# A change to a kernel

A Trainium2 kernel in raw Bass. Each change is traced through the code before it is run; then its result is given, and at the end why.

## The inputs

From the reference program:

~~~python
kernel_name = 'mk_adj_preln_d4_adj_128_38d3dd'
~~~

The reference program's inputs, by name, type and shape:

~~~text
x: float32 [64, 256, 128]
adj: float32 [256, 256]
L0_gnn_b_lin: float32 [256]
L0_gnn_a: float32 [256]
L1_gnn_Wi: float32 [128, 128]
L1_gnn_bi: float32 [128]
L1_gnn_We: float32 [256, 1]
L1_gnn_be: float32 [1]
L1_gnn_Wn: float32 [256, 128]
L1_gnn_bn: float32 [128]
L1_gnn_Wm: float32 [256, 128]
L1_gnn_bm: float32 [128]
L2_gnn_q: float32 [128, 128]
L2_gnn_k: float32 [128, 128]
L2_gnn_v: float32 [128, 128]
L3_gnn_w3_w: float32 [128, 256]
L3_gnn_w3_b: float32 [128]
L3_gnn_u3_w: float32 [128, 128]
L3_gnn_u3_b: float32 [128]
L3_gnn_w4_w: float32 [128, 256]
L3_gnn_w4_b: float32 [128]
L3_gnn_w5_w: float32 [128, 256]
L3_gnn_w5_b: float32 [128]
L3_gnn_u5_w: float32 [128, 128]
L3_gnn_u5_b: float32 [128]
~~~

## The kernel

This version passes the check below. Parts that the changes do not touch are left out, as marked.

~~~python
from contextlib import ExitStack
import concourse.bass as bass
from concourse import mybir
F32 = mybir.dt.float32
ALU = mybir.AluOpType
ACT = mybir.ActivationFunctionType
AXIS = mybir.AxisListType
P = 128
N = 256
NB = N // P
E = 256
EC = E // P
NEG_SLOPE0 = 0.2
MASK_ALPHA1 = 0.005
LN_EPS = 1e-5
STEPS = 5
LOGIT_BOUND2 = 8.0
GROUPS = 4
ROWS = P // GROUPS
LOTS_B = EC * ROWS
LOTS = 2 * LOTS_B
RING = 12
BLOCKS = GROUPS * NB
SUMMED_EVERY = 8
SUMMED_AT = SUMMED_EVERY - 1
SIGNED_FROM = 11
def summed(t):
    return t % LOTS_B // EC % SUMMED_EVERY == SUMMED_AT
def has_lot(t):
    return not (summed(t) and t % EC)
LOT_NUMBER = [sum(has_lot(n) for n in range(t)) for t in range(LOTS + 1)]
SUMMED_LOTS = [t for t in range(0, LOTS, EC) if summed(t)]
ROUNDS = LOT_NUMBER[LOTS] // RING
SUMMED_NODES = N // SUMMED_EVERY
def ring_place(t):
    return LOT_NUMBER[t] % RING, LOT_NUMBER[t] // RING
def last_lot(y):
    return max(t for t in range(y * LOTS_B, (y + 1) * LOTS_B) if has_lot(t))
def signed_block(t):
    for k in SUMMED_LOTS:
        if 0 <= t - (k - SIGNED_FROM) < BLOCKS:
            return k, t - (k - SIGNED_FROM)
    return None
LEAD = 3
POST = (dict(score=5, exp=6, transpose=11, copy=12, aggregate=15, tanh=17, residual=18),
        dict(score=5, exp=6, transpose=14, copy=16, aggregate=22, tanh=24, residual=25))
PRE = (dict(stats=36, factors=38, norm=40, transpose=45, copy=47, project=56, evacuate=59),
       dict(stats=31, factors=33, norm=35, transpose=39, copy=42, project=47, evacuate=50))
LN1 = dict(stats=20, factors=22, norm=23, transpose=28, copy=29)
L1 = dict(shift=24, project=32, exp=34, elu=35, edge_terms=40, edge_copy=42, tanh=42, mask=45, halves=46, aggregate=49, agg_copy=52, receive=56, recv_exp=58, recv_elu=59, out=61, residual=63)
LN2 = dict(stats=64, factors=66, norm=68, transpose=70, copy=72)
L2 = dict(project=78, copy=81, scores=86, tanh=89, exp=90, mask=93, aggregate=103, residual=106)
LN3 = dict(stats=107, factors=109, norm=111, transpose=115, copy=118)
L3_FROM, L3_PERIOD, L3_FIRST_MESSAGE = 118, 25, 115
L3 = dict(message=0, copy=3, gates=5, reset=9, update=11, candidate=13, z_gate=15, tanh=16, state=19, transpose=21, out=22, back=23)
def layer3_lot(s, stage):
    return (L3_FROM + s * L3_PERIOD + L3[stage]) % LOTS
SRC_COLS = slice(2 * N - 4, 2 * N)
LOADS0, LOADS_REST = 3, 21
SETUP_REST = dict(vector_raw=12, transpose=14, vector_turned=20, product=24, vector_product=30, ready=34)
DVE_CONST_A_WIDE, DVE_CONST_ALL = 5, 9
DVE_REST_TURNED, DVE_REST_ALL = 6, 7
VECTOR_BLOCK, VECTOR_START, SCALAR_BLOCK, POOL_BLOCK, POOL_START, VECTOR_SUMMED, POOL_SIGNED = 2.67, 0.69, 3.57, 4.5, 0.1, 3.92, 5.3
AHEAD = 3
LARGEST = 3.4028234e38
def stage_costs():
    vector, scalar, pool = [0.0] * LOTS, [0.0] * LOTS, [0.0] * LOTS
    def put(costs, table, at, **stages):
        for name, cost in stages.items():
            book(costs, at + table[name], cost)
    def book(costs, t, cost):
        costs[t % LOTS] += cost / 2
        costs[(t - AHEAD) % LOTS] += cost / 2
    for h in range(2):
        half = h * LOTS_B
        put(vector, POST[h], half, score=7, transpose=1.5, residual=3.4)
        put(scalar, POST[h], half, exp=8, copy=3, tanh=5)
        put(vector, PRE[h], half, stats=7.0)
        put(scalar, PRE[h], half, norm=7.7, copy=2.7, evacuate=32)
        put(pool, PRE[h], half, factors=12)
        book(pool, half, 7)
    for ln in (LN1, LN2, LN3):
        put(vector, ln, 0, stats=12.5)
        put(scalar, ln, 0, norm=15.4, copy=4.8)
        put(pool, ln, 0, factors=12)
    put(pool, L1, 0, shift=13, halves=13)
    put(vector, L1, 0, elu=10, edge_copy=1.3, mask=12, agg_copy=6, recv_elu=10, residual=6)
    put(scalar, L1, 0, exp=5.7, edge_copy=4.8, tanh=14.2, agg_copy=4.8, recv_exp=5.7)
    put(vector, L2, 0, mask=11.4, residual=11.8)
    put(scalar, L2, 0, copy=9.6, tanh=9.6, exp=9.5)
    for s in range(STEPS):
        for stage, cost in dict(update=7, state=18, out=6 if s == STEPS - 1 else 0).items():
            book(vector, layer3_lot(s, stage), cost)
        for stage, cost in dict(copy=4.8, reset=5.7, z_gate=5.7, tanh=5.7, back=4.8 if s < STEPS - 1 else 0).items():
            book(scalar, layer3_lot(s, stage), cost)
    return vector, scalar, pool
def share_blocks():
    vector, scalar, pool = stage_costs()
    shares, v, s, q = [], 0.0, 0.0, 0.0
    for t in range(LOTS):
        def costs(share):
            d, g, a = share
            return (v + VECTOR_START * (1 + d % 2) + d * VECTOR_BLOCK, q + (POOL_START + g * POOL_BLOCK if g else 0.0), s + a * SCALAR_BLOCK)
# ... lines 104 to 119 left out
SHARES = share_blocks()
VECTOR, POOL, SCALAR = range(3)
def lots_by(engine, t):
    place = ring_place(t)[0]
    having = [n for n in range(LOTS) if has_lot(n) and ring_place(n)[0] == place and SHARES[n][engine]]
    return sum(n < t for n in having), len(having)
def spare_blocks():
    spare = [0] * LOTS
    for h in range(2):
        for at in (POST[h]["transpose"], PRE[h]["stats"], PRE[h]["stats"]):
            spare[h * LOTS_B + at] += 1
    for ln in (LN1, LN2, LN3):
        spare[ln["stats"]] += 2
    for at in (L1["elu"], L1["recv_elu"], L2["residual"]):
        spare[at] += 1
    for s in range(STEPS):
        spare[layer3_lot(s, "state")] += 2
    return spare
SPARE_BLOCKS = spare_blocks()
# ... lines 139 to 151 left out
PIECES = [vector_pieces(t) for t in range(LOTS)]
def group_half(n):
    return divmod(n, NB)
def node(t, n):
    row = t % LOTS_B // EC
    g, half = group_half(n)
    return half * P + g * ROWS + row
def gnn_stack(nc, x, adj, L0_b, L0_a, L1_Wi, L1_bi, L1_We, L1_be, L1_Wn, L1_bn, L1_Wm, L1_bm, L2_q, L2_k, L2_v,
              L3_w3_w, L3_w3_b, L3_u3_w, L3_u3_b, L3_w4_w, L3_w4_b, L3_w5_w, L3_w5_b, L3_u5_w, L3_u5_b, out):
    BATCHES = x.shape[0]
    PAIRS = BATCHES // 2
# ... lines 163 to 165 left out
        def __init__(self, m):
            self.m = m
            self.has_main = m < PAIRS
            self.has_post = [1 <= m <= PAIRS, self.has_main]
            self.has_l12 = 1 <= m <= PAIRS
            self.has_l3 = m >= 2
            self.pre_next = m < PAIRS - 1
        def at(self, per_turn, more):
            return per_turn * self.m + more
    def need(eng, sem, value):
        if value > 0:
            eng.wait_ge(sem, value)
    def run_turns(eng, body):
        for m in range(PAIRS + 2):
            body(Turn(m))
    with ExitStack() as ctx:
        def sb(name, shape):
            return ctx.enter_context(nc.sbuf_tensor(name, shape, F32))
        def bank(name):
            return ctx.enter_context(nc.psum_tensor(name, [P, 512], F32))
        def sem(name):
            return ctx.enter_context(nc.semaphore(name))
# ... lines 188 to 190 left out
        A = sb("A", [P, NB, N])
        AT = sb("AT", [P, NB, N])
# ... lines 193 to 198 left out
        a_sign_raw = sb("a_sign_raw", [P, EC])
        b0_scaled = sb("b0_scaled", [P, EC])
        minus_b0 = sb("minus_b0", [P, EC])
        sigma = sb("sigma", [P, 1])
        sigma_b0 = sb("sigma_b0", [P, 1])
        sigma_limit = sb("sigma_limit", [P, 1])
        AT_scaled = sb("AT_scaled", [P, NB, N])
        lin_w = sb("lin_w", [P, P])
        maskT = sb("maskT", [P, NB, N])
        Wi = sb("Wi", [P, P])
        We = sb("We", [P, 2])
        be = sb("be", [P, 1])
        We_tgt_wide = sb("We_tgt_wide", [P, P])
        Wn = sb("Wn", [P, 2, P])
        Wm = sb("Wm", [P, 2, P])
        bm_half = sb("bm_half", [P, P])
        cols = sb("cols", [P, 7])
        bias3 = sb("bias3", [P, 3])
        Wv = sb("Wv", [P, P])
        turned = sb("turned", [P, 4, P])
        G = sb("G", [P, P])
        W345 = sb("W345", [P, 3, P])
        qT, kT, u3T, u5T_half = (turned[:, n, :] for n in range(4))
        X0 = sb("X0", [P, 2, NB, P])
        H0 = sb("H0", [P, 2, NB, P])
        H0T = sb("H0T", [P, 2, N])
        U = sb("U", [P, 2, EC, N])
# ... lines 226 to 231 left out
        W = sb("W", [P, 2, EC, N])
# ... lines 233 to 253 left out
        OUT = sb("OUT", [P, 4, P])
# ... lines 255 to 259 left out
        shift = sb("shift", [P, 3, 4])
        h1 = sb("h1", [P, 4, P])
        h1T = sb("h1T", [P, 2 * N])
        exp1 = sb("exp1", [P, 2 * N])
        xhT = sb("xhT", [P, 2 * N])
        xh = sb("xh", [P, 4, P])
        src_bias = sb("src_bias", [P, 4])
# ... lines 267 to 270 left out
        HV = sb("HV", [P, 4, P + 1])
# ... lines 272 to 286 left out
        S = [bank("S0"), bank("S1")]
        W_bank = [bank("W0"), bank("W1")]
# ... lines 289 to 313 left out
        edge_psum, src_ready, xh_ready, edge_tanh, edge_ready = (sem(n) for n in "edge_psum src_ready xh_ready edge_tanh edge_ready".split())
        agg1_psum, aggT_ready, selfT_ready = (sem(n) for n in "agg1_psum aggT_ready selfT_ready".split())
        x1_shifted, edge_halves = sem("x1_shifted"), sem("edge_halves")
        recv_psum, recv_exp, recv_min, recvT_ready = (sem(n) for n in "recv_psum recv_exp recv_min recvT_ready".split())
        out1_psum, x2_ready = sem("out1_psum"), sem("x2_ready")
        y_psum, yT_ready, hv_ready, logit_psum, tanh2_ready = (sem(n) for n in "y_psum yT_ready hv_ready logit_psum tanh2_ready".split())
        exp2_ready, weight2_ready, agg2_psum, inv2_ready, x3_ready = (sem(n) for n in "exp2_ready weight2_ready agg2_psum inv2_ready x3_ready".split())
# ... lines 321 to 325 left out
        def layer3_at(turn, t):
            pair = turn.m - 1 if t >= L3_FIRST_MESSAGE else turn.m - 2
            if t == L3_FIRST_MESSAGE:
                step, p = 0, L3["message"]
            else:
                step, p = divmod((t - L3_FROM) % LOTS, L3_PERIOD)
                if step == 0 and p == L3["message"]:
                    step = STEPS
            return pair, step, (p if 0 <= pair < PAIRS and step < STEPS else None)
        def layer3_parts(pair, s):
            if pair < PAIRS - 1 or s == 0:
                return [(slice(0, 2 * N), slice(0, 2 * NB), R0, R1, STEPS * pair + s + 1, (STEPS - 1) * pair + s)]
            return [(slice(y * N, (y + 1) * N), slice(y * NB, (y + 1) * NB), (R0, S[0])[y], (R1, S[1])[y],
                     STEPS * pair + 2 * s + y, (STEPS - 1) * pair + (2 * s - 2 + y if s > 1 else 1)) for y in range(2)]
        def rows(ap):
            return ap.rearrange("p (r d) -> p r d", d=P)
        block = ctx.enter_context(nc.Block())
        @block.sync
        def _(sp):
            def load(dst, src, done=loaded_rest):
                sp.dma_start(dst, src, allow_slow_non_contiguous=True).then_inc(done, 16)
            sp.sem_inc(out_stored, 16)
            sp.dma_start(X0[:, 0], x_rows[0]).then_inc(x_loaded, 16)
            load(A[:], adj.rearrange("(r p) j -> p r j", p=P), loaded)
            load(a_col[:], L0_a.rearrange("(c p) -> p c", p=P), loaded)
            load(b0_col[:], L0_b.rearrange("(c p) -> p c", p=P), loaded)
            load(Wi[:], L1_Wi)
            load(We[:], L1_We.rearrange("(c p) o -> p (c o)", p=P))
            load(be[:], L1_be.partition_broadcast(P))
            load(Wn[:], L1_Wn.rearrange("(c p) o -> p c o", p=P))
            load(Wm[:], L1_Wm.rearrange("(c p) o -> p c o", p=P))
            load(bm_half[:], L1_bm.partition_broadcast(P))
            for n, b in enumerate((L1_bi, L1_bn, L3_w3_b, L3_w4_b, L3_w5_b, L3_u3_b, L3_u5_b)):
                load(cols[:, n:n + 1], b.rearrange("(p o) -> p o", o=1))
            load(raw2[:, 0], L2_q)
            load(raw2[:, 1], L2_k)
            load(Wv[:], L2_v)
            for n, w in enumerate((L3_w3_w, L3_w4_w, L3_w5_w)):
                load(raw3[:, n], w)
            load(rawu[:, 0], L3_u3_w)
            load(rawu[:, 1], L3_u5_w)
            def body(turn):
# ... lines 368 to 381 left out
                if turn.has_l12:
                    sp.wait_ge(x3_ready, turn.at(1, 0))
                    sp.dma_start(X3_held[:], X3[:]).then_inc(x3_held, 16)
            run_turns(sp, body)
            sp.wait_ge(out_stored, 16 * (BATCHES + 1))
        @block.gpsimd
        def _(gp):
# ... lines 389 to 393 left out
            def factors(var_, minus_mean_, rstd_, shift_, width, sem_in, sem_rstd, sem_shift, value):
                gp.wait_ge(sem_in, value)
                gp.tensor_tensor(rstd_, var_, minus_half[:, 0:width], ALU.pow).then_inc(sem_rstd, 1)
                gp.wait_ge(sem_rstd, value)
                gp.tensor_tensor(shift_, minus_mean_, rstd_, ALU.mult).then_inc(sem_shift, 1)
            def pre(value):
                factors(var0[:], minus_mean0[:], rstd0[:], shift0[:], NB, pre_eps, pre_rstd, pre_shift, value)
            def norm(n, turn):
                factors(var[:, n], minus_mean[:, n], rstd[:, n], shift[:, n], 4, ln_eps[n], ln_rstd[n], ln_shift[n], turn.at(1, 0))
            def blocks(turn, t):
# ... lines 404 to 407 left out
                if p == 0:
                    gp.wait_ge(u_ready, turn.at(2, y + 1))
                    gp.wait_ge(w_ready, turn.at(2, y + 1))
                    gp.tensor_scalar(U_floor[:, y], U_signed[:, y], sigma_limit[:], None, ALU.min)
                    gp.tensor_scalar(U_ceiling[:, y], U_signed[:, y], sigma_limit[:], None, ALU.max).then_inc(clamps_ready, 1)
                if signed_block(t):
                    k, n = signed_block(t)
# ... lines 415 to 432 left out
            def layer1(t, turn):
                pair = turn.at(1, 0)
                if t == L1["shift"]:
                    if turn.m == 1:
                        gp.wait_ge(loaded_rest, 16 * LOADS_REST)
                        gp.wait_ge(dve_rest_const, DVE_REST_ALL)
                    need(gp, x2_ready, turn.at(1, -1))
                    gp.wait_ge(x1_ready, turn.at(2, 0))
                    gp.tensor_tensor(X1_shifted[:], X1[:], bm_half[:].unsqueeze(1).to_broadcast([P, 4, P]), ALU.add).then_inc(x1_shifted, 1)
                if t == L1["halves"]:
                    gp.wait_ge(edge_ready, pair)
                    gp.tensor_tensor(edge_sum[:].rearrange("p (y n) -> p y n", y=2), edge[:, :, 0], edge[:, :, 1], ALU.add).then_inc(edge_halves, 1)
            pre(1)
            def body(turn):
                for t in range(LOTS):
                    y, p = divmod(t, LOTS_B)
                    if turn.has_main:
                        blocks(turn, t)
                    if turn.has_l12:
                        layer1(t, turn)
                    if p == PRE[y]["factors"] and turn.has_main and (y == 0 or turn.pre_next):
                        pre(turn.at(2, y + 2))
                    for n, ln in enumerate((LN1, LN2, LN3)):
                        if t == ln["factors"] and turn.has_l12:
                            norm(n, turn)
            run_turns(gp, body)
        @block.vector
        def _(dve):
            def constant(ins, step, done=dve_const):
                ins.then_inc(done, 1)
                dve.wait_ge(done, step)
            def setup_layer0():
                constant(dve.memset(a_window[:], 0.0), 2)
                dve.wait_ge(loaded, 16 * LOADS0)
                dve.tensor_scalar(a_minus[:], a_col[:], -1.0, None, ALU.mult)
                constant(dve.tensor_scalar(a_sign_raw[:], a_col[:], 0.0, 2.0, ALU.is_ge, ALU.mult), 3)
# ... lines 469 to 479 left out
                dve.wait_ge(pe_const, 1)
                constant(dve.tensor_copy(AT[:], R0[:].rearrange("p (r i) -> p r i", r=NB)), 7)
                dve.wait_ge(pe_const, 2)
                dve.tensor_scalar(AT_scaled[:, 1], S[1][:, N:2 * N], -1.0, None, ALU.mult)
                constant(dve.tensor_copy(AT_scaled[:, 0], S[1][:, 0:N]), 8)
                constant(dve.tensor_copy(lin_w[:], R1[:, 0:P]), DVE_CONST_ALL)
            def setup_rest(t):
                if t == SETUP_REST["vector_raw"]:
                    dve.wait_ge(loaded_rest, 16 * LOADS_REST)
                    dve.memset(ones[:], 1.0)
                    dve.memset(HV[:, :, P:P + 1], 1.0)
                    dve.tensor_copy(We_tgt_wide[:], We[:, 1:2].to_broadcast([P, P]))
                    dve.tensor_scalar(bm_half[:], bm_half[:], 0.5, None, ALU.add)
                    dve.tensor_tensor(bias3[:, 0:2], cols[:, 2:4], cols[:, 5:6].to_broadcast([P, 2]), ALU.add)
                    constant(dve.tensor_tensor(bias3[:, 2:3], cols[:, 4:5], cols[:, 6:7], ALU.add), 1, dve_rest_const)
                    constant(dve.tensor_scalar(bias3[:, 0:2], bias3[:, 0:2], 0.5, None, ALU.mult), 2, dve_rest_const)
                    constant(dve.tensor_scalar(maskT_tmp, AT[:], 0.0, -0.5 * MASK_ALPHA1, ALU.not_equal, ALU.mult), 3, dve_rest_const)
                    constant(dve.tensor_scalar(maskT_tmp, maskT_tmp, 0.5 * MASK_ALPHA1, None, ALU.add), 4, dve_rest_const)
                    dve.scalar_tensor_tensor(maskT[:], AT[:], 0.5, maskT_tmp, ALU.mult, ALU.add)
                if t == SETUP_REST["vector_turned"]:
                    dve.wait_ge(pe_rest_const, 1)
                    dve.tensor_copy(turned[:, 0:3], R1[:, 0:3 * P].rearrange("p (n k) -> p n k", n=3))
                    dve.tensor_scalar(turned[:, 3], R1[:, 3 * P:4 * P], 0.5, None, ALU.mult)
                    constant(dve.tensor_copy(W345[:], R0[:, 0:3 * P].rearrange("p (n k) -> p n k", n=3)), 5, dve_rest_const)
                    constant(dve.tensor_tensor(W345[:, 0], W345[:, 0], W345[:, 1], ALU.subtract), DVE_REST_TURNED, dve_rest_const)
# ... lines 505 to 508 left out
            def start_lot(turn, t):
                pieces, at_once = PIECES[t]
                lot.update(turn=turn, t=t, pieces=pieces, done=0)
                place, rnd = ring_place(t)
                need(dve, freed[place], turn.at(ROUNDS, rnd))
                if t % LOTS_B == 0:
                    dve.wait_ge(w_ready, turn.at(2, t // LOTS_B + 1))
                while lot["done"] < at_once:
                    one_piece()
# ... lines 518 to 546 left out
            def finish_lot():
                while lot["done"] < len(lot["pieces"]):
                    one_piece()
            def pre(p, y, value):
                if p == PRE[1 - y]["stats"]:
                    dve.wait_ge(x_loaded, value * 16)
                    for r in range(NB):
                        last = dve.bn_stats(st0[:, r], X0[:, y, r])
                    last.then_inc(pre_stats, 1)
                    one_piece()
                    dve.wait_ge(pre_stats, value)
                    for r in range(NB):
                        last = dve.bn_aggr(mv0[:, r], st0[:, r])
                    last.then_inc(pre_mv, 1)
                    one_piece()
                    dve.wait_ge(pre_mv, value)
                    dve.tensor_scalar(minus_mean0[:], mv0[:, :, 0], -1.0, None, ALU.mult)
                    dve.tensor_scalar(var0[:], mv0[:, :, 1], LN_EPS, None, ALU.add).then_inc(pre_eps, 1)
            def post(p, y, value, lots_done):
                if p == POST[1 - y]["score"]:
# ... lines 567 to 572 left out
                if p == POST[1 - y]["transpose"]:
# ... lines 574 to 576 left out
                    dve.wait_ge(inv_ready, value)
                    dve.tensor_scalar(half_inv[:], inv_sum[:], 0.5, None, ALU.mult).then_inc(half_inv_ready, 1)
                if p == POST[1 - y]["residual"]:
                    dve.wait_ge(tanh0_ready, value)
                    dve.scalar_tensor_tensor(X1[:, NB * y:NB * y + NB], tanh0[:], 0.5, X0[:, y], ALU.mult,
                                             ALU.add).then_inc(x1_ready, 1)
            def stats(t, ln, n, src, pair):
                if t == ln["stats"]:
                    for r in range(4):
                        last = dve.bn_stats(st[:, n, r], src[:, r])
                    last.then_inc(ln_stats[n], 1)
                    one_piece()
                    dve.wait_ge(ln_stats[n], pair)
                    for r in range(4):
                        last = dve.bn_aggr(mv[:, n, r], st[:, n, r])
                    last.then_inc(ln_mv[n], 1)
                    one_piece()
                    dve.wait_ge(ln_mv[n], pair)
                    dve.tensor_scalar(minus_mean[:, n], mv[:, n, :, 0], -1.0, None, ALU.mult)
                    dve.tensor_scalar(var[:, n], mv[:, n, :, 1], LN_EPS, None, ALU.add).then_inc(ln_eps[n], 1)
            def elu(bank_, bias, exp_, dst, sem_exp, sem_min, sem_out, turn):
                dve.wait_ge(sem_exp, turn.at(1, 0))
                dve.tensor_scalar(exp_[:], exp_[:], 1.0, 1.0, ALU.min, ALU.subtract).then_inc(sem_min, 1)
                one_piece()
                dve.wait_ge(sem_min, turn.at(1, 0))
                dve.scalar_tensor_tensor(dst[:], bank_[:], bias, exp_[:], ALU.add, ALU.max).then_inc(sem_out, 1)
            def layer1(t, turn):
                pair = turn.at(1, 0)
                if t == LN1["stats"]:
                    dve.wait_ge(x1_ready, turn.at(2, 0))
                stats(t, LN1, 0, X1, pair)
                if t == L1["elu"]:
                    elu(W_bank[1], cols[:, 0:1], exp1, xhT, xh_exp, xh_min, xhT_ready, turn)
                if t == L1["edge_copy"]:
                    dve.wait_ge(edge_psum, pair)
                    dve.tensor_scalar(src_bias[:], side[1][:, SRC_COLS], be[:], 0.5, ALU.add, ALU.mult).then_inc(src_ready, 1)
                if t == L1["mask"]:
                    dve.wait_ge(edge_tanh, pair)
                    for y in range(2):
                        last = dve.scalar_tensor_tensor(edge[:, y], edge[:, y], 1.0, maskT[:], ALU.add, ALU.mult)
                    last.then_inc(edge_ready, 1)
                if t == L1["agg_copy"]:
                    dve.wait_ge(agg1_psum, pair)
                    dve.tensor_tensor(selfT[:], xhT[:], S[1][:], ALU.mult).then_inc(selfT_ready, 1)
                if t == L1["recv_elu"]:
                    elu(S[1], cols[:, 1:2], exp1r, recvT, recv_exp, recv_min, recvT_ready, turn)
                if t == L1["residual"]:
                    dve.wait_ge(out1_psum, pair)
                    dve.wait_ge(x1_shifted, pair)
                    dve.tensor_tensor(X2[:], S[1][:].rearrange("p (r d) -> p r d", r=4), X1_shifted[:],
                                      ALU.add).then_inc(x2_ready, 1)
            def layer2(t, turn):
                pair = turn.at(1, 0)
                if t == LN2["stats"]:
                    dve.wait_ge(x2_ready, pair)
                stats(t, LN2, 1, X2, pair)
                if t == L2["mask"]:
                    dve.wait_ge(exp2_ready, pair)
                    dve.tensor_tensor(weight2[:], weight2[:], AT[:].unsqueeze(1).to_broadcast([P, 2, NB, N]),
                                      ALU.mult).then_inc(weight2_ready, 1)
                if t == L2["residual"]:
                    dve.wait_ge(agg2_psum, pair)
                    for y, bank_ in enumerate((S[0], W_bank[0])):
                        sums = bank_[:, 0:NB * (P + 1)].rearrange("p (r d) -> p r d", r=NB)
                        last = dve.reciprocal(inv2[:, NB * y:NB * y + NB], sums[:, :, P])
                    last.then_inc(inv2_ready, 1)
                    one_piece()
                    dve.wait_ge(inv2_ready, pair)
                    need(dve, x3_held, turn.at(16, -16))
                    for n in range(4):
                        bank_, r = (S[0], W_bank[0])[n // NB], n % NB
                        last = dve.scalar_tensor_tensor(X3[:, n], bank_[:, r * (P + 1):r * (P + 1) + P], inv2[:, n:n + 1],
                                                        X2[:, n], ALU.mult, ALU.add)
                    last.then_inc(x3_ready, 1)
            def layer3(t, turn):
                if turn.has_l12:
                    if t == LN3["stats"]:
                        dve.wait_ge(x3_ready, turn.at(1, 0))
                    stats(t, LN3, 2, X3, turn.at(1, 0))
                pair, s, p = layer3_at(turn, t)
                if p is None:
                    return
                for cols_, blocks_, _, gates, step, _ in layer3_parts(pair, s):
                    if p == L3["update"]:
                        dve.wait_ge(tr_ready, step)
                        dve.scalar_tensor_tensor(rh[:, cols_], tr[:, cols_], 1.0, h3T[:, cols_], ALU.add, ALU.mult).then_inc(rh_ready, 1)
                    if p == L3["state"]:
                        dve.wait_ge(cand_ready, step)
                        dve.tensor_tensor(diff[:, cols_], cand[:, cols_], h3T[:, cols_], ALU.subtract).then_inc(diff_ready, 1)
                        one_piece()
                        dve.wait_ge(diff_ready, step)
                        dve.wait_ge(tz_ready, step)
                        dve.scalar_tensor_tensor(gated[:, cols_], tz[:, cols_], 1.0, diff[:, cols_], ALU.add,
                                                 ALU.mult).then_inc(gated_ready, 1)
                        one_piece()
                        dve.wait_ge(gated_ready, step)
                        dve.scalar_tensor_tensor(h3T[:, cols_], gated[:, cols_], 0.5, h3T[:, cols_], ALU.mult,
                                                 ALU.add).then_inc(state_ready, 1)
                    if p == L3["out"] and s == STEPS - 1:
                        dve.wait_ge(state_psum, step)
                        dve.wait_ge(out_stored, turn.at(32, -48))
                        dve.wait_ge(x3_held, 16 * (pair + 1))
                        dve.tensor_tensor(OUT[:, blocks_], rows(gates[:, cols_]), X3_held[:, blocks_], ALU.add).then_inc(out_ready, 1)
            dve.memset(minus_half[:], -0.5).then_inc(dve_const, 1)
            pre(PRE[1]["stats"], 0, 1)
            setup_layer0()
            def half_done(turn, y):
                place, rnd = ring_place(last_lot(1 - y))
                return freed[place], turn.at(ROUNDS, rnd + 1 - (ROUNDS if y == 0 else 0))
# ... lines 686 to 703 left out
        def _(act):
            def blocks(turn, t):
# ... lines 706 to 718 left out
                last.then_inc(by_act[place], 1)
            def pre(p, y, value):
                if p == PRE[1 - y]["norm"]:
                    act.wait_ge(pre_shift, value)
                    for r in range(NB):
                        last = act.activation(H0[:, y, r], X0[:, y, r], ACT.Relu, bias=shift0[:, r:r + 1], scale=rstd0[:, r:r + 1])
                    last.then_inc(h0_ready, 1)
                if p == PRE[1 - y]["copy"]:
                    act.wait_ge(h0T_psum, value)
                    act.activation(H0T[:, y], side[y][:, 0:N], ACT.Copy).then_inc(h0T_ready, 1)
                if p == PRE[1 - y]["evacuate"]:
                    act.wait_ge(uw_psum, value)
                    for c in range(EC):
                        last = act.activation(U[:, y, c], side[y][:, c * N:(c + 1) * N], ACT.Identity, bias=b0_scaled[:, c:c + 1])
                    last.then_inc(u_ready, 1)
                    for c in range(EC):
                        act.activation(U_minus[:, y, c], side[y][:, c * N:(c + 1) * N], ACT.Identity, bias=minus_b0[:, c:c + 1], scale=-1.0)
                    act.activation(U_signed[:, y], side[y][:, N + SUMMED_AT:2 * N:SUMMED_EVERY], ACT.Identity, bias=sigma_b0[:], scale=sigma[:])
                    act.activation(W_signed[:, y], W_bank[y][:, N:2 * N], ACT.Identity, scale=sigma[:])
                    act.activation(W[:, y], W_bank[y][:].rearrange("p (c n) -> p c n", c=EC), ACT.Copy).then_inc(u_evacuated, 1)
                    act.wait_ge(u_evacuated, value)
                    act.activation(W_scalar[y][:], W_bank[y][:], ACT.Copy).then_inc(w_ready, 1)
# ... lines 741 to 756 left out
            def norm(t, ln, n, src, dst, pair):
                if t == ln["norm"]:
                    act.wait_ge(ln_shift[n], pair)
                    for r in range(4):
                        last = act.activation(dst[:, r], src[:, r], ACT.Relu, bias=shift[:, n, r:r + 1], scale=rstd[:, n, r:r + 1])
                    last.then_inc(h_ready[n], 1)
            def layer1(t, turn):
                pair = turn.at(1, 0)
                norm(t, LN1, 0, X1, h1, pair)
                if t == LN1["copy"]:
                    act.wait_ge(hT_psum[0], pair)
                    act.activation(h1T[:], S[1][:], ACT.Copy).then_inc(hT_ready[0], 1)
                if t == L1["exp"]:
                    act.wait_ge(xh_psum, pair)
                    act.activation(exp1[:], W_bank[1][:], ACT.Exp, bias=cols[:, 0:1]).then_inc(xh_exp, 1)
                if t == L1["edge_copy"]:
                    act.wait_ge(edge_psum, pair)
                    act.activation(xh[:], W_bank[1][:].rearrange("p (r d) -> p r d", r=4), ACT.Copy).then_inc(xh_ready, 1)
                if t == L1["tanh"]:
                    act.wait_ge(src_ready, pair)
                    for y in range(2):
                        for r in range(NB):
                            n = NB * y + r
                            last = act.activation(edge[:, y, r], S[1][:, y * N:(y + 1) * N], ACT.Tanh,
                                                  bias=src_bias[:, n:n + 1], scale=0.5)
                    last.then_inc(edge_tanh, 1)
                if t == L1["agg_copy"]:
                    act.wait_ge(agg1_psum, pair)
                    act.activation(aggT[:], W_bank[1][:], ACT.Copy).then_inc(aggT_ready, 1)
                if t == L1["recv_exp"]:
                    act.wait_ge(recv_psum, pair)
                    act.activation(exp1r[:], S[1][:], ACT.Exp, bias=cols[:, 1:2]).then_inc(recv_exp, 1)
            def layer2(t, turn):
                pair = turn.at(1, 0)
                norm(t, LN2, 1, X2, h2, pair)
                if t == LN2["copy"]:
                    act.wait_ge(hT_psum[1], pair)
                    act.activation(h2T[:], W_bank[0][:], ACT.Copy).then_inc(hT_ready[1], 1)
                if t == L2["copy"]:
                    act.wait_ge(y_psum, pair)
                    act.activation(YT[:], S[0][:], ACT.Copy).then_inc(yT_ready, 1)
                    act.activation(HV[:, :, 0:P], W_bank[0][:].rearrange("p (r d) -> p r d", r=4), ACT.Copy).then_inc(hv_ready, 1)
                if t == L2["tanh"]:
                    act.wait_ge(logit_psum, pair)
                    for y, bank_ in enumerate((S[0], W_bank[0])):
                        last = act.activation(logit2[:, y], bank_[:].rearrange("p (r n) -> p r n", r=NB), ACT.Tanh,
                                              scale=float(P) ** -0.5 / LOGIT_BOUND2)
                    last.then_inc(tanh2_ready, 1)
                if t == L2["exp"]:
                    act.wait_ge(tanh2_ready, pair)
                    act.activation(weight2[:], logit2[:], ACT.Exp, scale=LOGIT_BOUND2).then_inc(exp2_ready, 1)
            def layer3(t, turn):
                if turn.has_l12:
                    norm(t, LN3, 2, X3, h3, turn.at(1, 0))
                    if t == LN3["copy"]:
                        act.wait_ge(hT_psum[2], turn.at(1, 0))
                        act.activation(h3T[:], R1[:], ACT.Copy).then_inc(hT_ready[2], 1)
                pair, s, p = layer3_at(turn, t)
                if p is None:
                    return
                for cols_, blocks_, messages, gates, step, _ in layer3_parts(pair, s):
                    if p == L3["copy"]:
                        act.wait_ge(m_psum, step)
                        act.activation(mT[:, cols_], messages[:, cols_], ACT.Copy).then_inc(mT_ready, 1)
                    if p == L3["reset"]:
                        act.wait_ge(r_psum, step)
                        act.activation(tr[:, cols_], gates[:, cols_], ACT.Tanh, bias=bias3[:, 1:2], scale=0.5).then_inc(tr_ready, 1)
                    if p == L3["z_gate"]:
                        act.wait_ge(z_psum, step)
                        act.activation(tz[:, cols_], gates[:, cols_], ACT.Tanh, bias=bias3[:, 0:1], scale=0.5).then_inc(tz_ready, 1)
                    if p == L3["tanh"]:
                        act.wait_ge(cand_psum, step)
                        act.activation(cand[:, cols_], messages[:, cols_], ACT.Tanh, bias=bias3[:, 2:3]).then_inc(cand_ready, 1)
                    if p == L3["back"] and s < STEPS - 1:
                        act.wait_ge(state_psum, step)
                        act.activation(h3[:, blocks_], rows(gates[:, cols_]), ACT.Copy).then_inc(state_back, 1)
            for p in sorted(PRE[1].values()):
                pre(p, 0, 1)
            def body(turn):
                for t in range(LOTS):
# ... lines 837 to 839 left out
                    if turn.m == 0 and t == SETUP_REST["ready"]:
                        act.wait_ge(loaded_rest, 16 * LOADS_REST)
                        act.wait_ge(dve_rest_const, DVE_REST_ALL)
                    if turn.has_post[y]:
# ... lines 844 to 852 left out
        def _(pe):
            def mm(dst, lhsT, rhs, start=True, stop=True):
                return pe.matmul(dst, lhsT, rhs, start=start, stop=stop)
            def setup_layer0():
                pe.wait_ge(gp_const, 2)
                pe.wait_ge(loaded, 16 * LOADS0)
                for j in range(NB):
                    for i in range(NB):
# ... lines 861 to 869 left out
            def setup_rest(t):
                if t == SETUP_REST["transpose"]:
                    pe.wait_ge(loaded_rest, 16 * LOADS_REST)
                    for n, w in enumerate((raw2[:, 0], raw2[:, 1], rawu[:, 0], rawu[:, 1])):
                        pe.transpose(R1[:, n * P:(n + 1) * P], w, ident[:])
# ... lines 875 to 878 left out
                if t == SETUP_REST["product"]:
                    pe.wait_ge(dve_rest_const, DVE_REST_TURNED)
                    mm(R0[:, 0:P], qT, kT).then_inc(pe_rest_const, 1)
                if t == SETUP_REST["ready"]:
                    pe.wait_ge(dve_rest_const, DVE_REST_ALL)
# ... lines 884 to 893 left out
                    pe.wait_ge(h0T_ready, turn.at(2, y + 1))
                    pe.matmul(S[y][:].rearrange("p (r j) -> p r j", r=NB), lin_w[:],
                              H0T[:, y].unsqueeze(1).to_broadcast([P, NB, N]), start=True, stop=False,
                              skip_group_check=True)
                for engine, done in ((VECTOR, by_dve), (SCALAR, by_act), (POOL, by_pool)):
                    if SHARES[t][engine]:
                        before, per_turn = lots_by(engine, t)
                        pe.wait_ge(done[place], turn.at(per_turn, before + 1))
                for g in range(GROUPS):
                    last = pe.matmul(S[y][g * ROWS:(g + 1) * ROWS, :], a_window[:, c, ROWS - 1 - row:2 * ROWS - 1 - row],
                                     ring[:, place, g], start=False, stop=t == last_lot(y), skip_group_check=True)
                last.then_inc(freed[place], 1)
            def pre(p, y, value, bank_read=None, src_read=None):
                if p == PRE[1 - y]["transpose"]:
                    if src_read is not None:
                        pe.wait_ge(*src_read)
                    pe.wait_ge(h0_ready, value)
                    for r in range(NB):
                        last = pe.transpose(side[y][:, r * P:(r + 1) * P], H0[:, y, r], ident[:])
                    last.then_inc(h0T_psum, 1)
                if p == PRE[1 - y]["project"]:
                    pe.wait_ge(h0T_ready, value)
                    if bank_read is not None:
                        pe.wait_ge(*bank_read)
                    for j, bank_ in enumerate((side[y], W_bank[y])):
                        for c in range(EC):
                            last = mm(bank_[:, c * N:(c + 1) * N], AT_scaled[:, j, c * P:(c + 1) * P], H0T[:, y])
                    last.then_inc(uw_psum, 1)
# ... lines 922 to 934 left out
            def turn_blocks(n, bank_):
                for r in range(4):
                    last = pe.transpose(bank_[:, r * P:(r + 1) * P], (h1, h2, h3)[n][:, r], ident[:])
                last.then_inc(hT_psum[n], 1)
            def layer1(t, turn):
                pair = turn.at(1, 0)
                if t == LN1["transpose"]:
                    pe.wait_ge(h_ready[0], pair)
                    turn_blocks(0, S[1])
                if t == L1["project"]:
                    pe.wait_ge(hT_ready[0], pair)
                    mm(W_bank[1][:], Wi[:], h1T[:]).then_inc(xh_psum, 1)
                if t == L1["edge_terms"]:
                    pe.wait_ge(xhT_ready, pair)
                    mm(S[1][:], We_tgt_wide[:], xhT[:])
                    for n in range(4):
                        mm(side[1][:, SRC_COLS.start + n:SRC_COLS.start + n + 1], xhT[:, n * P:(n + 1) * P], We[:, 0:1])
                    for n in range(4):
                        last = pe.transpose(W_bank[1][:, n * P:(n + 1) * P], xhT[:, n * P:(n + 1) * P], ident[:])
                    last.then_inc(edge_psum, 1)
                if t == L1["aggregate"]:
                    pe.wait_ge(xh_ready, pair)
                    pe.wait_ge(edge_ready, pair)
                    for y in range(2):
                        for r in range(NB):
                            mm(W_bank[1][:, y * N:(y + 1) * N], xh[:, NB * y + r], edge[:, y, r], r == 0, r == NB - 1)
                    pe.wait_ge(edge_halves, pair)
                    mm(S[1][:], ones[:], edge_sum[:]).then_inc(agg1_psum, 1)
                if t == L1["receive"]:
                    pe.wait_ge(aggT_ready, pair)
                    pe.wait_ge(selfT_ready, pair)
                    mm(S[1][:], Wn[:, 0], aggT[:], True, False)
                    mm(S[1][:], Wn[:, 1], selfT[:], False, True).then_inc(recv_psum, 1)
                if t == L1["out"]:
                    pe.wait_ge(recvT_ready, pair)
                    for n in range(4):
                        mm(S[1][:, n * P:(n + 1) * P], recvT[:, n * P:(n + 1) * P], Wm[:, 0], True, False)
                        last = mm(S[1][:, n * P:(n + 1) * P], xhT[:, n * P:(n + 1) * P], Wm[:, 1], False, True)
                    last.then_inc(out1_psum, 1)
            def layer2(t, turn):
                pair = turn.at(1, 0)
                if t == LN2["transpose"]:
                    pe.wait_ge(h_ready[1], pair)
                    turn_blocks(1, W_bank[0])
                if t == L2["project"]:
                    pe.wait_ge(hT_ready[1], pair)
                    pe.wait_ge(max_ready, turn.at(2, 1 if turn.has_main else 0))
                    mm(S[0][:], G[:], h2T[:])
                    for n in range(4):
                        last = mm(W_bank[0][:, n * P:(n + 1) * P], h2T[:, n * P:(n + 1) * P], Wv[:])
                    last.then_inc(y_psum, 1)
                if t == L2["scores"]:
                    pe.wait_ge(yT_ready, pair)
                    pe.wait_ge(hv_ready, pair)
                    for y, bank_ in enumerate((S[0], W_bank[0])):
                        for r in range(NB):
                            n = NB * y + r
                            last = mm(bank_[:, r * N:(r + 1) * N], h2T[:, n * P:(n + 1) * P], YT[:, y * N:(y + 1) * N])
                    last.then_inc(logit_psum, 1)
                if t == L2["aggregate"]:
                    pe.wait_ge(weight2_ready, pair)
                    for y, bank_ in enumerate((S[0], W_bank[0])):
                        for i in range(NB):
                            for r in range(NB):
                                last = mm(bank_[:, i * (P + 1):(i + 1) * (P + 1)], weight2[:, y, r, i * P:(i + 1) * P],
                                          HV[:, NB * y + r], r == 0, r == NB - 1)
                    last.then_inc(agg2_psum, 1)
            def layer3(t, turn):
                if t == LN3["transpose"] and turn.has_l12:
                    pe.wait_ge(h_ready[2], turn.at(1, 0))
                    need(pe, out_ready, turn.at(1, -1))
                    turn_blocks(2, R1)
                pair, s, p = layer3_at(turn, t)
                if p is None:
                    return
                for cols_, blocks_, messages, gates, step, back in layer3_parts(pair, s):
                    if p == L3["message"]:
                        if s == 0:
                            pe.wait_ge(h_ready[2], pair + 1)
                        else:
                            pe.wait_ge(state_back, back)
                        for n in range(blocks_.start, blocks_.stop, NB):
                            for r in range(NB):
                                last = mm(messages[:, n * P:(n + NB) * P], h3[:, n + r], AT[:, r], r == 0, r == NB - 1)
                        last.then_inc(m_psum, 1)
                    if p == L3["gates"]:
                        pe.wait_ge(mT_ready, step)
                        if s == 0:
                            pe.wait_ge(hT_ready[2], pair + 1)
                        mm(gates[:, cols_], W345[:, 1], mT[:, cols_], True, False)
                        mm(gates[:, cols_], u3T, h3T[:, cols_], False, True).then_inc(r_psum, 1)
                        mm(messages[:, cols_], W345[:, 2], mT[:, cols_], True, False)
                    if p == L3["candidate"]:
                        pe.wait_ge(tr_ready, step)
                        pe.matmul(gates[:, cols_], W345[:, 0], mT[:, cols_], start=False, stop=True,
                                  skip_group_check=True).then_inc(z_psum, 1)
                        pe.wait_ge(rh_ready, step)
                        mm(messages[:, cols_], u5T_half, rh[:, cols_], False, True).then_inc(cand_psum, 1)
                    if p == L3["transpose"]:
                        pe.wait_ge(state_ready, step)
                        pe.wait_ge(tz_ready, step)
                        for n in range(blocks_.start, blocks_.stop):
                            last = pe.transpose(gates[:, n * P:(n + 1) * P], h3T[:, n * P:(n + 1) * P], ident[:])
                        last.then_inc(state_psum, 1)
# ... lines 1039 to 1042 left out
            def body(turn):
                for t in range(LOTS):
                    if turn.has_main and has_lot(t):
                        lot(turn, t)
                    t += LEAD
                    if t >= LOTS:
                        continue
                    y, p = divmod(t, LOTS_B)
                    if turn.m == 0:
                        setup_rest(t)
                    if turn.has_post[y]:
                        post(p, 1 - y, turn.at(2, y))
                    if turn.has_l12:
                        layer1(t, turn)
                        layer2(t, turn)
                    if turn.has_main and (y == 0 or turn.pre_next):
                        pre(p, 1 - y, turn.at(2, y + 2), (x3_ready if y else aggT_ready, turn.at(1, 0)) if turn.has_l12 else None,
                            (src_ready, turn.at(1, 0)) if turn.has_l12 and y == 0 else None)
                    layer3(t, turn)
            run_turns(pe, body)
_INS = ["x", "adj", "L0_gnn_b_lin", "L0_gnn_a", "L1_gnn_Wi", "L1_gnn_bi", "L1_gnn_We", "L1_gnn_be", "L1_gnn_Wn",
        "L1_gnn_bn", "L1_gnn_Wm", "L1_gnn_bm", "L2_gnn_q", "L2_gnn_k", "L2_gnn_v", "L3_gnn_w3_w", "L3_gnn_w3_b",
        "L3_gnn_u3_w", "L3_gnn_u3_b", "L3_gnn_w4_w", "L3_gnn_w4_b", "L3_gnn_w5_w", "L3_gnn_w5_b", "L3_gnn_u5_w",
        "L3_gnn_u5_b"]
def kernel(**inputs):
    import numpy as np
    import concourse.bacc as bacc
    from concourse.bass_utils import run_bass_kernel_spmd
    nc = bacc.Bacc("TRN2", target_bir_lowering=False, num_devices=1)
    arrays, args = {}, []
    for name in _INS:
        a = np.ascontiguousarray(inputs[name])
        arrays[f"in_{name}"] = a
        args.append(nc.dram_tensor(f"in_{name}", a.shape, mybir.dt.from_np(a.dtype), kind="ExternalInput").ap())
    out = nc.dram_tensor("out", inputs["x"].shape, F32, kind="ExternalOutput").ap()
# ... lines 1078 to 1081 left out
~~~

## The check

Each version is built for the chip and then run in the instruction-level simulator with its race detector on. The run must end, and the outputs must be finite and agree with the reference within bounds. A version can fail by a data race, a semaphore race, a deadlock, NaN or inf, wrong values, a read of memory that it has not written, or a refusal by the build. The simulator fills memory that was never written with NaN and refuses most reads of bytes that still belong to an earlier tile.

## Change 1, to the kernel above

~~~diff
--- before.py
+++ after.py
@@ -47,7 +47,7 @@
 PRE = (dict(stats=36, factors=38, norm=40, transpose=45, copy=47, project=56, evacuate=59),
        dict(stats=31, factors=33, norm=35, transpose=39, copy=42, project=47, evacuate=50))
 LN1 = dict(stats=20, factors=22, norm=23, transpose=28, copy=29)
-L1 = dict(shift=24, project=32, exp=34, elu=35, edge_terms=40, edge_copy=42, tanh=42, mask=45, halves=46, aggregate=49, agg_copy=52, receive=56, recv_exp=58, recv_elu=59, out=61, residual=63)
+L1 = dict(shift=24, project=32, exp=34, elu=35, edge_terms=40, edge_copy=42, source=43, tanh=44, mask=46, halves=47, aggregate=49, agg_copy=52, receive=56, recv_exp=58, recv_elu=59, out=61, residual=63)
 LN2 = dict(stats=64, factors=66, norm=68, transpose=70, copy=72)
 L2 = dict(project=78, copy=81, scores=86, tanh=89, exp=90, mask=93, aggregate=103, residual=106)
 LN3 = dict(stats=107, factors=109, norm=111, transpose=115, copy=118)
@@ -55,8 +55,7 @@
 L3 = dict(message=0, copy=3, gates=5, reset=9, update=11, candidate=13, z_gate=15, tanh=16, state=19, transpose=21, out=22, back=23)
 def layer3_lot(s, stage):
     return (L3_FROM + s * L3_PERIOD + L3[stage]) % LOTS
-SRC_COLS = slice(2 * N - 4, 2 * N)
-LOADS0, LOADS_REST = 3, 21
+LOADS0, LOADS_REST = 3, 22
 SETUP_REST = dict(vector_raw=12, transpose=14, vector_turned=20, product=24, vector_product=30, ready=34)
 DVE_CONST_A_WIDE, DVE_CONST_ALL = 5, 9
 DVE_REST_TURNED, DVE_REST_ALL = 6, 7
@@ -84,7 +83,7 @@
         put(scalar, ln, 0, norm=15.4, copy=4.8)
         put(pool, ln, 0, factors=12)
     put(pool, L1, 0, shift=13, halves=13)
-    put(vector, L1, 0, elu=10, edge_copy=1.3, mask=12, agg_copy=6, recv_elu=10, residual=6)
+    put(vector, L1, 0, elu=10, source=8, mask=12, agg_copy=6, recv_elu=10, residual=6)
     put(scalar, L1, 0, exp=5.7, edge_copy=4.8, tanh=14.2, agg_copy=4.8, recv_exp=5.7)
     put(vector, L2, 0, mask=11.4, residual=11.8)
     put(scalar, L2, 0, copy=9.6, tanh=9.6, exp=9.5)
@@ -208,6 +207,7 @@
         Wi = sb("Wi", [P, P])
         We = sb("We", [P, 2])
         be = sb("be", [P, 1])
+        We_src = sb("We_src", [P, P])
         We_tgt_wide = sb("We_tgt_wide", [P, P])
         Wn = sb("Wn", [P, 2, P])
         Wm = sb("Wm", [P, 2, P])
@@ -352,6 +352,7 @@
             load(Wi[:], L1_Wi)
             load(We[:], L1_We.rearrange("(c p) o -> p (c o)", p=P))
             load(be[:], L1_be.partition_broadcast(P))
+            load(We_src[:], L1_We.rearrange("k o -> (k o)")[0:P].partition_broadcast(P))
             load(Wn[:], L1_Wn.rearrange("(c p) o -> p c o", p=P))
             load(Wm[:], L1_Wm.rearrange("(c p) o -> p c o", p=P))
             load(bm_half[:], L1_bm.partition_broadcast(P))
@@ -489,6 +490,7 @@
                     dve.memset(ones[:], 1.0)
                     dve.memset(HV[:, :, P:P + 1], 1.0)
                     dve.tensor_copy(We_tgt_wide[:], We[:, 1:2].to_broadcast([P, P]))
+                    dve.tensor_scalar(be[:], be[:], 0.5, None, ALU.mult)
                     dve.tensor_scalar(bm_half[:], bm_half[:], 0.5, None, ALU.add)
                     dve.tensor_tensor(bias3[:, 0:2], cols[:, 2:4], cols[:, 5:6].to_broadcast([P, 2]), ALU.add)
                     constant(dve.tensor_tensor(bias3[:, 2:3], cols[:, 4:5], cols[:, 6:7], ALU.add), 1, dve_rest_const)
@@ -607,9 +609,12 @@
                 stats(t, LN1, 0, X1, pair)
                 if t == L1["elu"]:
                     elu(W_bank[1], cols[:, 0:1], exp1, xhT, xh_exp, xh_min, xhT_ready, turn)
-                if t == L1["edge_copy"]:
-                    dve.wait_ge(edge_psum, pair)
-                    dve.tensor_scalar(src_bias[:], side[1][:, SRC_COLS], be[:], 0.5, ALU.add, ALU.mult).then_inc(src_ready, 1)
+                if t == L1["source"]:
+                    dve.wait_ge(xh_ready, pair)
+                    for n in range(4):
+                        last = dve.tensor_tensor_reduce(exp1[:, n * P:(n + 1) * P], xh[:, n], We_src[:], 0.5, be[:],
+                                                        ALU.mult, ALU.add, accum_out=src_bias[:, n:n + 1])
+                    last.then_inc(src_ready, 1)
                 if t == L1["mask"]:
                     dve.wait_ge(edge_tanh, pair)
                     for y in range(2):
@@ -903,10 +908,8 @@
                     last = pe.matmul(S[y][g * ROWS:(g + 1) * ROWS, :], a_window[:, c, ROWS - 1 - row:2 * ROWS - 1 - row],
                                      ring[:, place, g], start=False, stop=t == last_lot(y), skip_group_check=True)
                 last.then_inc(freed[place], 1)
-            def pre(p, y, value, bank_read=None, src_read=None):
+            def pre(p, y, value, bank_read=None):
                 if p == PRE[1 - y]["transpose"]:
-                    if src_read is not None:
-                        pe.wait_ge(*src_read)
                     pe.wait_ge(h0_ready, value)
                     for r in range(NB):
                         last = pe.transpose(side[y][:, r * P:(r + 1) * P], H0[:, y, r], ident[:])
@@ -947,8 +950,6 @@
                 if t == L1["edge_terms"]:
                     pe.wait_ge(xhT_ready, pair)
                     mm(S[1][:], We_tgt_wide[:], xhT[:])
-                    for n in range(4):
-                        mm(side[1][:, SRC_COLS.start + n:SRC_COLS.start + n + 1], xhT[:, n * P:(n + 1) * P], We[:, 0:1])
                     for n in range(4):
                         last = pe.transpose(W_bank[1][:, n * P:(n + 1) * P], xhT[:, n * P:(n + 1) * P], ident[:])
                     last.then_inc(edge_psum, 1)
@@ -1056,8 +1057,7 @@
                         layer1(t, turn)
                         layer2(t, turn)
                     if turn.has_main and (y == 0 or turn.pre_next):
-                        pre(p, 1 - y, turn.at(2, y + 2), (x3_ready if y else aggT_ready, turn.at(1, 0)) if turn.has_l12 else None,
-                            (src_ready, turn.at(1, 0)) if turn.has_l12 and y == 0 else None)
+                        pre(p, 1 - y, turn.at(2, y + 2), (x3_ready if y else aggT_ready, turn.at(1, 0)) if turn.has_l12 else None)
                     layer3(t, turn)
             run_turns(pe, body)
 _INS = ["x", "adj", "L0_gnn_b_lin", "L0_gnn_a", "L1_gnn_Wi", "L1_gnn_bi", "L1_gnn_We", "L1_gnn_be", "L1_gnn_Wn",
~~~

### Trace

1. The hunks in order, with what each touches.
- The `L1` table gains `source=43`. It moves `tanh` 42 to 44, `mask` 45 to 46 and `halves` 46 to 47.
- `SRC_COLS` goes, and `LOADS_REST` becomes 22.
- `stage_costs` books `source=8` on vector in place of `edge_copy=1.3`.
- `We_src` is a new SBUF tensor [P, P].
- A new DMA loads `We_src`.
- `be` is halved in place in `setup_rest`.
- The vector `edge_copy` stage, which read PSUM `side[1]`, becomes four `tensor_tensor_reduce`. They read SBUF `xh`, `We_src` and `be`, and write `exp1` and `src_bias`.
- PE `pre` loses its `src_read` wait on `src_ready`.
- PE `edge_terms` loses four one-column matmuls into `side[1]`.
- The call of `pre` drops its last argument.

2. Load count. The loads on `loaded_rest` are `Wi`, `We`, `be`, `We_src`, `Wn`, `Wm` and `bm_half`, which is 7. Seven `cols` make 14, two `raw2` and `Wv` make 17, three `raw3` make 20, and two `rawu` make 22. Every waiter uses `16 * LOADS_REST` = 352, so it passes only when all have landed.

3. Contents of `We_src`. The old load `"(c p) o -> p (c o)"` into [P, 2] makes `L1_We` [256, 1], and column 0 of `We` is elements 0 to 127. The new view flattens to 256 elements and takes `[0:P]`, the same 128. `partition_broadcast(P)` puts them along the free dimension on every partition, in the form already used for the 1-D `L1_bm` into a [P, P] tensor. The step-0 repetition is on the source side, and the Trainium skill's DMA page says a source may repeat.

4. Who writes `We_src` and `be` before the first read? Vector waits `loaded_rest` at 352 in lot 12 of turn 0, ahead of `dve.tensor_scalar(be[:], be[:], 0.5, ...)`. The first `source` stage is in turn 1, on the same engine, so the DMA bytes are ordered.
The halved `be` is a vector write read by a later vector instruction. The Trainium skill's VectorE page warns that the drain alone does not make that safe. After the `be` write come `bm_half`, `bias3` and then `constant(..., 1, dve_rest_const)`, which waits for an instruction behind it on a FIFO engine. Several more such waits follow before turn 1, so this read is safe.

5. Is the arithmetic the same? Formerly `src_bias` = (sum of xhT × We + be) × 0.5. The transposes in `edge_terms` turn `xhT[:, n*P:(n+1)*P]` into [node, feature], and `xh[:, n]` copies that block. So `xh[:, n] * We_src` summed along the free dimension is the source term of node block n, on the node's partition.
With scale 0.5 on the products and an already halved `be` as the start of the sum, the result is 0.5 × sum + 0.5 × be. This depends on `scalar` seeding the accumulator unscaled. The argument order `0.5, be[:], ALU.mult, ALU.add` and the new halving agree with that reading. The Trainium skill does not describe this builder's scalar, so a small doubt remains.

6. Operands. Both tensor inputs are SBUF fp32 [P, 128] from partition 0, so the quadrants agree. The output is 128 columns of `exp1`; the accumulator target is [P, 1] fp32. `be` is a [P, 1] fp32 pointer. No PSUM operand remains in this stage.

7. `exp1` as scratch. For pair 1, ACT writes it at lot 34 (`xh_exp`). Vector rewrites it in `elu` (`xh_min`), then reads it in the STT that raises `xhT_ready`. PE waits `xhT_ready` before the transposes; ACT waits `edge_psum` before `xh`; vector waits `xh_ready` before the new writes. The read of `exp1` has therefore completed.
For the next pair, ACT's `exp` writes `exp1` again. ACT has already waited `src_ready` for the earlier pair at `tanh`, and that is raised by the last of the four reduces. The other three finish before it on FIFO vector. The four slices are disjoint: columns 0, 128, 256, 384.

8. `xh` has a new reader. Its writer is ACT, with `xh_ready` = pair. Vector waits `xh_ready` at pair. Can ACT overwrite `xh` for pair + 1 while vector reads? ACT's own `act.wait_ge(src_ready, pair)` comes between, so no. `xh_ready` has one incrementer, one step per pair, and now two waiters with the same target, which leaves each wait a single meaning.

9. `src_bias`. ACT reads it in four `Tanh` after `src_ready`. The next vector write, one pair later, follows vector's `dve.wait_ge(edge_tanh, pair)` at `mask`. The four columns are separate accumulator outputs. The increment sits on the fourth reduce, so the signal depends on its accumulator output counting as part of that instruction.

10. Waits that went with removed code. Vector no longer waits `edge_psum`; ACT does at `edge_copy`, and vector follows through `xh_ready`. ACT's tanh reads `S[1]`, written ahead of the transposes that raise `edge_psum`, already waited by ACT.
PE no longer waits `src_ready` before the `side[1]` transposes at lot 45. Was that wait covering any other reader? Layer 1 no longer touches `side[1]`. ACT's older reads of it in `evacuate` precede its `norm`, whose `h0_ready` PE still waits. Uses of `side` inside `post` are left out. The printed vector stage writing `X1` precedes `LN1`, and PE waits `hT_ready[0]` at `project`, lot 32, which depends on `x1_ready`. Thus the preceding post stages of both halves are upstream of that wait.
The other removed guard protected only the deleted columns 508 to 511.

11. Bank conflicts. `W_bank[1]` is read by ACT into `xh`; PE's aggregate waits `xh_ready` and `edge_ready`. `S[1]` is read by the tanh; PE's ones-matmul waits `edge_halves`, which follows `edge_ready` and `edge_tanh`. Removing the vector read of `side[1]` leaves one less pairing.

12. Can the new lots deadlock? The chain is PE lot 40 (issued at lot index 37), ACT 42, vector 43, ACT 44, vector 46, Pool 47, PE 49 (issued at index 46). The ring holds 12 lots. Vector at 43 needs places from about twelve lots earlier freed, which PE passes before index 37. Pool at 47 needs places freed well before PE stops at 46. PE at index 46 needs lots only up to 46 from its producers. Every engine can reach its signal.

13. Changed costs alter `SHARES`, whose rule is partly left out; counts such as `lots_by` are derived from it. `put(vector, L1, ...)` finds key `source`, and `edge_copy` still exists for scalar. `We_src` adds 512 bytes per partition; the total cannot be formed.

14. Weighing. No ordering fault, count fault or missing writer was found. The riskiest new access is the reuse of `exp1` and `xh` across pairs, closed by `act.wait_ge(src_ready, pair)`. The remaining doubt is the seed semantics of the reduce and the unseen share rule. The forecast is a pass.

Verdict before the run: it passes the check (chance of passing: 80 in 100).

### Result

The version passed the check. It also gave the right result on a Trainium2 chip.

## Why change 1 passed

A near version failed with a data race:

~~~text
PsumBankConflict: PSUM bank conflict (core 0): Activation READ(W1) and the earlier DVE READ(W1) both use PSUM bank 3, partitions 0-31, and nothing orders them: the earlier instruction is DVE instruction #379 and engine Activation is only synchronized with DVE instructions through #366.
[cut]
~~~

From that version to this one (the hunks that bear on the fault; 3 others are left out):

~~~diff
--- before.py
+++ after.py
@@ -48,5 +48,5 @@
        dict(stats=31, factors=33, norm=35, transpose=39, copy=42, project=47, evacuate=50))
 LN1 = dict(stats=20, factors=22, norm=23, transpose=28, copy=29)
-L1 = dict(shift=24, project=32, exp=34, elu=35, edge_terms=40, edge_copy=42, tanh=42, mask=45, halves=46, aggregate=49, agg_copy=52, receive=56, recv_exp=58, recv_elu=59, out=61, residual=63)
+L1 = dict(shift=24, project=32, exp=34, elu=35, edge_terms=40, edge_copy=42, source=43, tanh=44, mask=46, halves=47, aggregate=49, agg_copy=52, receive=56, recv_exp=58, recv_elu=59, out=61, residual=63)
 LN2 = dict(stats=64, factors=66, norm=68, transpose=70, copy=72)
 L2 = dict(project=78, copy=81, scores=86, tanh=89, exp=90, mask=93, aggregate=103, residual=106)
@@ -610,8 +610,8 @@
                 if t == L1["elu"]:
                     elu(W_bank[1], cols[:, 0:1], exp1, xhT, xh_exp, xh_min, xhT_ready, turn)
-                if t == L1["edge_copy"]:
-                    dve.wait_ge(edge_psum, pair)
+                if t == L1["source"]:
+                    dve.wait_ge(xh_ready, pair)
                     for n in range(4):
-                        last = dve.tensor_tensor_reduce(exp1[:, n * P:(n + 1) * P], W_bank[1][:, n * P:(n + 1) * P], We_src[:], 0.5, be[:],
+                        last = dve.tensor_tensor_reduce(exp1[:, n * P:(n + 1) * P], xh[:, n], We_src[:], 0.5, be[:],
                                                         ALU.mult, ALU.add, accum_out=src_bias[:, n:n + 1])
                     last.then_inc(src_ready, 1)
~~~

The place most easily broken is the pair of readers of `W_bank[1]` once the source term is built from the transposed block. Here ACT alone reads the transposed block from that bank, in `act.activation(xh[:], W_bank[1][:]...)`. Vector runs after `dve.wait_ge(xh_ready, pair)` and takes `xh[:, n]` from SBUF.

The near version had vector wait `edge_psum` and read `W_bank[1][:, n * P:(n + 1) * P]`, while ACT at `edge_copy` waited the same `edge_psum` and read the same bank. One semaphore released both readers and neither waited on the other. The message reports Activation READ(W1) against DVE READ(W1), bank 3, partitions 0-31. It gives the DVE read as instruction #379, past the #366 that ACT is synchronized with, and names no source line; among the printed reads of that bank only a reduce and the `xh` copy are left unordered. The other printed vector read of that bank, in `elu`, reaches ACT through `xhT_ready`, PE and `edge_psum`.

The rule comes from the message, and the Trainium skill's PSUM page agrees: two engines on one bank and quadrant collide, reads against reads included. The near version on a chip is not run.

The move adds an ACT-to-vector step, hence `source=43` and `tanh=44`; the wait, not the lot number, gives the order. Later reuse of `xh` and `exp1` is closed by `act.wait_ge(src_ready, pair)`.

The trace in hindsight. The forecast was right. Step 6 decided it with "No PSUM operand remains in this stage", together with step 8's wait on `xh_ready`; step 11 names ACT as the reader into `xh` but does not spell out the two-reader collision that the near version met. Recounted: 7 + 7 + 3 + 3 + 2 = 22 loads, target 352; `We_src` takes 512 bytes per partition. Steps 10, 12 and 13 rested partly on left-out lines of `post`, the piece helpers and `share_blocks`. The passing simulator run settles for the checker the seed reading of step 5, the legality of the reduce, the fit in space and the shares; the separate correct chip run supports the values and the accumulator signal there.

To carry over. When a vector stage is moved to a PSUM bank that ACT also reads, check that one reader waits on the other, since a shared wait on the PE producer leaves even two reads unordered. Reading the SBUF copy after its ready semaphore closes it, as here.
